# A change to a kernel

A Trainium2 kernel in Tile for eight cores. Each change is traced through the code before it is run; then its result is given, and at the end why.

## The inputs

From the reference program:

~~~python
kernel_name = 'mk_macaron_d1_jaxref_r8_7b21a2'
_drawn_inputs = setup_float32
def setup_float32(seed: int=0):
    np.random.seed(seed)
    _w = jnp.asarray
    def _L0_attn_setup():
        import jax, jax.numpy as jnp
        import numpy as np
        HIDDEN = 256
        N_HEADS = 16
        N_KV_HEADS = 4
        HEAD_DIM = 128
        THETA = 10000.0
        MASK_NEG = -2.3819763e+38
        def apply_rotary_emb(x, theta=THETA):
            B, S, H, D = x.shape
            half = D // 2
            freqs = 1.0 / theta ** (jnp.arange(0, D, 2, dtype=jnp.float32) / D)
            ang = jnp.arange(S, dtype=jnp.float32)[:, None] * freqs[None, :]
            cos = jnp.cos(ang)[None, :, None, :]
            sin = jnp.sin(ang)[None, :, None, :]
            xf = x.astype(jnp.float32)
            x1, x2 = (xf[..., :half], xf[..., half:])
            real = x1 * cos - x2 * sin
            imag = x1 * sin + x2 * cos
            return jnp.concatenate([real, imag], axis=-1).astype(x.dtype)
        key = jax.random.key(0)
        k1, k2, k3 = jax.random.split(key, 3)
        B, S = (2, 256)
        lim_qkv = 1.0 / np.sqrt(HIDDEN)
        lim_o = 1.0 / np.sqrt(N_HEADS * HEAD_DIM)
        x = jax.random.normal(k1, (B, S, HIDDEN), dtype=jnp.float32)
        Wqkv = jax.random.uniform(k2, (HIDDEN, (N_HEADS + 2 * N_KV_HEADS) * HEAD_DIM), minval=-lim_qkv, maxval=lim_qkv, dtype=jnp.float32)
        Wo = jax.random.uniform(k3, (N_HEADS * HEAD_DIM, HIDDEN), minval=-lim_o, maxval=lim_o, dtype=jnp.float32)
        return {'x': x, 'Wqkv': Wqkv, 'Wo': Wo}
    _L0_attn_in = _L0_attn_setup()
    def _L0_ffn_setup():
        import jax, jax.numpy as jnp
        import numpy as np
        B, T, D, F, E, K = (2, 128, 256, 96, 16, 2)
        key = jax.random.key(0)
        k0, k1, k2, k3, k4 = jax.random.split(key, 5)
        scale = 0.02
        return {'x': jax.random.normal(k0, (B, T, D), dtype=jnp.float32), 'router_w': jax.random.normal(k1, (D, E), dtype=jnp.float32) * scale, 'gate_w': jax.random.normal(k2, (E, D, F), dtype=jnp.float32) * scale, 'up_w': jax.random.normal(k3, (E, D, F), dtype=jnp.float32) * scale, 'down_w': jax.random.normal(k4, (E, F, D), dtype=jnp.float32) * scale}
    _L0_ffn_in = _L0_ffn_setup()
    _d = {'L0_attn_x': _L0_attn_in['x'], 'L0_attn_Wqkv': _L0_attn_in['Wqkv'], 'L0_attn_Wo': _L0_attn_in['Wo'], 'L0_ffn_router_w': _L0_ffn_in['router_w'], 'L0_ffn_gate_w': _L0_ffn_in['gate_w'], 'L0_ffn_up_w': _L0_ffn_in['up_w'], 'L0_ffn_down_w': _L0_ffn_in['down_w']}
    _x0 = _d['L0_attn_x']
    _d['L0_attn_x'] = jax.random.normal(jax.random.fold_in(jax.random.key(0), 1), (4, 512, 256), dtype=_x0.dtype)
    del _x0
    return _d
def setup_float32(seed=0):
    import zlib
    import numpy as np
    out = dict(_drawn_inputs(seed))
    spreads = {}
    factors = {'L0_ffn_router_w': 8.0,
     'L0_ffn_gate_w': 7.789,
     'L0_ffn_up_w': 7.719,
     'L0_ffn_down_w': 7.69}
    for name, (base, spread) in spreads.items():
        noise = np.random.default_rng([zlib.crc32(name.encode()), seed]).standard_normal(out[name].shape)
        drawn = base * np.exp(spread * noise) if base else spread * noise
        out[name] = jnp.asarray(drawn.astype(out[name].dtype))
    for name, factor in factors.items():
        out[name] = (out[name] * factor).astype(out[name].dtype)
    return out
def setup_inputs():
    return {k: jnp.asarray(v).astype(jnp.bfloat16) for k, v in setup_float32(0).items()}
~~~

## The kernel

This version passes the check below.

~~~python
import numpy as np
import ml_dtypes
from concourse import mybir, bass
from concourse.libnrt import PhysicalAddress
import concourse.replica_groups as rg
dt = mybir.dt
A = mybir.ActivationFunctionType
OP = mybir.AluOpType
F32, F16, BF = dt.float32, dt.float16, dt.bfloat16
PSUM = bass.MemoryType.PSUM
ENG = mybir.EngineType
def input_shard_spec():
    return {"L0_attn_x": (("core_a", "core_b"), None, None)}
def _tables():
    half = 64
    fr = 1.0 / 10000.0 ** (np.arange(0, 128, 2, dtype=np.float64) / 128)
    cs = np.zeros((2, 128, 2, 256), np.float32)
    bias = np.zeros((2, 128, 2), np.float32)
    for h in range(2):
        pos = np.concatenate([h * 128 + np.arange(128), (3 - h) * 128 + np.arange(128)])
        ang = (pos[None, :].astype(np.float32) * fr[:, None].astype(np.float32)).astype(np.float64)
        c, s = np.cos(ang), np.sin(ang)
        cs[h, :half, 0] = c
        cs[h, half:, 0] = c
        cs[h, :half, 1] = -s
        cs[h, half:, 1] = s
        bias[h, :, 0] = 0.0 if h == 1 else -1e30
        bias[h, :, 1] = 0.0 if h == 0 else -1e30
    sel = np.zeros((32, 4, 128), np.float32)
    for j in range(4):
        for p in range(128):
            e = 4 * j + p // 32
            sel[e, j, p] = 0.25
            sel[16 + e, j, p] = 0.25
    perm = np.zeros((128, 128), np.float32)
    for d in range(128):
        perm[(d + 64) % 128, d] = 1.0
    return (cs.astype(ml_dtypes.bfloat16), bias, sel.astype(np.float16), np.eye(128, dtype=np.float16),
            perm.astype(ml_dtypes.bfloat16))
def kernel(tc, ins, outs):
    nc = tc.nc
    x = ins["L0_attn_x"]
    wqkv_d, wo_d = ins["L0_attn_Wqkv"], ins["L0_attn_Wo"]
    rw_d, gw_d, uw_d, dw_d = (ins["L0_ffn_" + n] for n in ("router_w", "gate_w", "up_w", "down_w"))
    out = outs[0]
    cs_n, bias_n, sel_n, id_n, perm_n = _tables()
    cs_d = nc.inline_tensor(cs_n, name="rope_cs")
    bias_d = nc.inline_tensor(bias_n, name="part_bias")
    sel_d = nc.inline_tensor(sel_n, name="sel_tab")
    perm_d = nc.inline_tensor(perm_n, name="perm_tab")
    id_d = nc.inline_tensor(id_n, name="ident_tab")
    from contextlib import ExitStack
    with ExitStack() as es:
        cst = es.enter_context(tc.tile_pool(name="cst", bufs=1))
        sm = es.enter_context(tc.tile_pool(name="sm", bufs=4))
        wk = es.enter_context(tc.tile_pool(name="wk", bufs=3))
        ps = es.enter_context(tc.tile_pool(name="ps", bufs=6, space=PSUM))
        pa = es.enter_context(tc.tile_pool(name="pa", bufs=1, space=PSUM))
        gw = cst.tile([128, 2, 1536], BF, name="gw")
        uw = cst.tile([128, 2, 1536], BF, name="uw")
        def load_gu(eng, w, wd, j, k):
            eng.dma_start(out=w[:, k, j * 384:(j + 1) * 384].rearrange("d (e f) -> d e f", e=4),
                          in_=wd[4 * j:4 * j + 4, k * 128:(k + 1) * 128, :].rearrange("e d f -> d e f"))
        pid = nc.sync.partition_id()
        hh = pid % 2
        xb = cst.tile([128, 2, 256], BF, name="xb")
        nc.sync.dma_start(out=xb[:, 0, :], in_=x[0, bass.ds(hh * 128, 128), :])
        nc.sync.dma_start(out=xb[:, 1, :], in_=x[0, bass.ds((3 - hh) * 128, 128), :])
        ident = cst.tile([128, 128], F16, name="ident")
        nc.scalar.dma_start(out=ident[:], in_=id_d[:])
        load_gu(nc.scalar, gw, gw_d, 0, 0)
        load_gu(nc.scalar, gw, gw_d, 0, 1)
        load_gu(nc.scalar, uw, uw_d, 0, 0)
        load_gu(nc.scalar, uw, uw_d, 0, 1)
        rw = cst.tile([128, 2, 16], BF, name="rw")
        nc.sync.dma_start(out=rw[:], in_=rw_d.rearrange("(k p) e -> p k e", p=128))
        sel = cst.tile([32, 4, 128], F16, name="sel")
        nc.sync.dma_start(out=sel[:], in_=sel_d[:])
        for j in range(1, 4):
            for (w, wd) in ((gw, gw_d), (uw, uw_d)):
                for k in range(2):
                    load_gu(nc.sync, w, wd, j, k)
        dw = cst.tile([128, 12, 256], BF, name="dw")
        nc.sync.dma_start(out=dw[:].rearrange("p (j c) d -> p j c d", c=3),
                          in_=dw_d.rearrange("e f d -> (e f) d").rearrange("(j p c) d -> p j c d", j=4, c=3))
        wqkv = cst.tile([128, 2, 3072], BF, name="wqkv")
        wsrc = wqkv_d.rearrange("(k p) f -> p k f", p=128)
        nc.sync.dma_start(out=wqkv[:, :, 2048:3072], in_=wsrc[:, :, 2048:3072])
        cs = cst.tile([128, 2, 256], BF, name="cs")
        nc.sync.dma_start(out=cs[:], in_=cs_d[bass.ds(hh, 1)].rearrange("o p a t -> (o p) a t"))
        pb = cst.tile([128, 2], F32, name="pb")
        nc.sync.dma_start(out=pb[:], in_=bias_d[bass.ds(hh, 1)].rearrange("o p a -> (o p) a"))
        perm = cst.tile([128, 128], BF, name="perm")
        nc.sync.dma_start(out=perm[:], in_=perm_d[:])
        nc.sync.dma_start(out=wqkv[:, :, 0:2048], in_=wsrc[:, :, 0:2048])
        wo = cst.tile([128, 16, 256], BF, name="wo")
        nc.sync.dma_start(out=wo[:], in_=wo_d.rearrange("(h p) d -> p h d", p=128))
        nhalf = cst.tile([128, 1], F32, name="nhalf")
        nc.gpsimd.memset(nhalf[:], -0.5)
        dmy = cst.tile([128, 1], F32, name="dmy")
        nc.scalar.activation(dmy[:], nhalf[:], A.Silu)
        gat = [cst.tile([128, 8, 256], BF, name="gat%d" % t) for t in range(2)]
        for t in range(2):
            nc.gpsimd.memset(gat[t][:], 0.0)
        kv = cst.tile([128, 2056], BF, name="kv")
        kvp = cst.tile([128, 2056], BF, name="kvp")
        kT = kv[:, 0:1024].rearrange("p (g t) -> p g t", g=4)
        vA = kv[:, 1024:2056].rearrange("p (t g d) -> p t g d", t=2, g=4)
        kTp = kvp[:, 0:1024].rearrange("p (g t) -> p g t", g=4)
        vAp = kvp[:, 1024:2056].rearrange("p (t g d) -> p t g d", t=2, g=4)
        for t in range(2):
            nc.vector.memset(vA[:, t, :, 128:129], 1.0)
        def mm(tag="mm", shape=(128, 512), d=F32, name="mm"):
            return ps.tile(list(shape), d, name=name, tag="mm")
        def tsl(t):
            return slice(t * 128, (t + 1) * 128)
        def ln(xin):
            st = sm.tile([128, 6], F32, name="st")
            nc.vector.bn_stats(st[:], xin)
            mv = sm.tile([128, 2], F32, name="mv")
            nc.vector.bn_aggr(mv[:], st[:])
            ve = sm.tile([128, 1], F32, name="ve")
            nc.vector.tensor_scalar(ve[:], mv[:, 1:2], 1e-5, None, OP.add)
            rs = sm.tile([128, 1], F32, name="rs")
            nc.gpsimd.tensor_tensor(rs[:], ve[:], nhalf[:], op=OP.pow)
            hi = wk.tile([128, 256], F16, name="hi")
            nc.vector.tensor_scalar(hi[:], xin, mv[:, 0:1], rs[:], OP.subtract, OP.mult)
            return mv, rs, hi
        def tpose(src, xT, t, cp):
            tp = mm(shape=(128, 2, 128), d=F16, name="tp")
            for k in range(2):
                nc.tensor.transpose(tp[:, k], src[:, k * 128:(k + 1) * 128], ident[:])
            cp(xT[:, :, tsl(t)], tp[:])
        class Moe:
            def __init__(self, nm):
                self.xT = cst.tile([128, 2, 256], F16, name="xT" + nm)
                self.lT = cst.tile([128, 2, 256], F16, name="lT" + nm)
                self.cT = cst.tile([32, 256], F16, name="cT" + nm)
                self.cb = cst.tile([128, 4, 256], F32, name="cb" + nm)
                self.hs = [cst.tile([128, 2, 256], F16, name="h%d%s" % (p, nm)) for p in range(6)]
                self.gu = {}
                self.su = {}
                self.l = {}
            def ln_hi(self, xin, t):
                self.l[t] = (xin,) + ln(xin)
            def t_hi(self, t):
                tpose(self.l[t][3], self.xT, t, nc.vector.tensor_copy)
            def lo(self, t):
                xin, mv, rs, hi = self.l[t]
                xn = wk.tile([128, 256], F32, name="xn")
                nc.vector.tensor_scalar(xn[:], xin, mv[:, 0:1], rs[:], OP.subtract, OP.mult)
                lo = wk.tile([128, 256], F16, name="lo")
                nc.vector.tensor_tensor(lo[:], xn[:], hi[:], op=OP.subtract)
                tpose(lo, self.lT, t, nc.scalar.copy)
            def router(self, t):
                lg = mm(shape=(128, 16), name="lg")
                i = 0
                for src in (self.xT, self.lT):
                    for k in range(2):
                        nc.tensor.matmul(lg[:], src[:, k, tsl(t)], rw[:, k], start=i == 0, stop=i == 3)
                        i += 1
                m8 = sm.tile([128, 8], F32, name="m8")
                nc.vector.max(m8[:], lg[:])
                nm_ = sm.tile([128, 1], F32, name="nmid")
                nc.vector.tensor_scalar(nm_[:], m8[:, 0:1], m8[:, 1:2], -0.5, OP.add, OP.mult)
                th = sm.tile([128, 16], F32, name="th")
                nc.scalar.activation(th[:], lg[:], A.Tanh, bias=nm_[:])
                mk = sm.tile([128, 16], F32, name="mk")
                nc.vector.tensor_scalar(mk[:], lg[:], m8[:, 1:2], None, OP.is_ge)
                c = sm.tile([128, 16], F32, name="c")
                nc.vector.scalar_tensor_tensor(c[:], th[:], 1.0, mk[:], OP.add, OP.mult)
                ch = sm.tile([128, 32], F16, name="ch")
                nc.vector.tensor_copy(ch[:, 0:16], c[:])
                nc.vector.tensor_tensor(ch[:, 16:32], c[:], ch[:, 0:16], op=OP.subtract)
                self.l[t] = ch
            def ctr(self, t):
                ct = mm(shape=(32, 128), d=F16, name="ct")
                nc.tensor.transpose(ct[:], self.l[t][:], ident[:])
                nc.vector.tensor_copy(self.cT[:, tsl(t)], ct[:])
            def cbm(self):
                for jj in range(2):
                    cp = mm(shape=(128, 2, 256), name="cp")
                    for i in range(2):
                        nc.tensor.matmul(cp[:, i], sel[:, 2 * jj + i], self.cT[:], start=True, stop=True)
                    nc.scalar.copy(self.cb[:, 2 * jj:2 * jj + 2], cp[:])
            def gum(self, p, cols=slice(0, 256)):
                if p not in self.gu:
                    self.gu[p] = (mm(shape=(128, 2, 256), name="gp"), mm(shape=(128, 2, 256), name="up"))
                gp, up = self.gu[p]
                for (acc, w) in ((gp, gw), (up, uw)):
                    for i in range(2):
                        j, c = divmod(2 * p + i, 3)
                        for k in range(2):
                            nc.tensor.matmul(acc[:, i, cols], w[:, k, j * 384 + c:j * 384 + c + 382:3],
                                             self.xT[:, k, cols], start=k == 0, stop=k == 1)
            def act(self, p):
                gp, up = self.gu[p]
                s = wk.tile([128, 2, 256], F32, name="s")
                nc.scalar.activation(s[:], gp[:], A.Silu)
                su = wk.tile([128, 2, 256], F32, name="su", bufs=6)
                nc.vector.tensor_tensor(su[:], s[:], up[:], op=OP.mult)
                self.su[p] = su
            def hm(self, p):
                j0, j1 = (2 * p) // 3, (2 * p + 1) // 3
                cb = self.cb[:, j0:j0 + 1].broadcast_to([128, 2, 256]) if j0 == j1 else self.cb[:, j0:j0 + 2]
                eng = nc.gpsimd if p in (0, 2, 3) else nc.vector
                eng.tensor_tensor(self.hs[p][:], self.su[p][:], cb, op=OP.mult)
            def down(self, y, t, prange, first, last):
                for p in prange:
                    for i in range(2):
                        nc.tensor.matmul(y[:], self.hs[p][:, i, tsl(t)], dw[:, 2 * p + i],
                                         start=(p == first and i == 0), stop=(p == last and i == 1))
        y0s = [None, None]
        def ytile(t):
            return pa.tile([128, 256], F32, name="y%d" % t)
        es.enter_context(tc.manual_schedule(engines={ENG.PE}))
        x1 = cst.tile([128, 2, 256], F32, name="x1")
        aT = cst.tile([128, 2, 256], F16, name="aT")
        m = Moe("a")
        for t in range(2):
            m.ln_hi(xb[:, t], t)
        for t in range(2):
            m.t_hi(t)
        def moe_rest(m, fin):
            m.gum(2); m.act(2)
            for t in range(2):
                m.ctr(t)
            m.gum(3); m.act(3)
            m.cbm()
            for p in range(4):
                m.hm(p)
            m.gum(4); m.act(4); m.hm(4)
            m.gum(5); m.act(5); m.hm(5)
            y0, y1 = ytile(0), ytile(1)
            m.down(y0, 0, range(0, 5), 0, 5)
            m.down(y1, 1, range(0, 4), 0, 5)
            m.down(y0, 0, [5], 0, 5)
            fin(0, y0)
            m.down(y1, 1, [4, 5], 0, 5)
            fin(1, y1)
        m.gum(0); m.act(0)
        for t in range(2):
            m.lo(t)
        m.gum(1); m.act(1)
        for t in range(2):
            m.router(t)
        lns = {}
        def fin1(t, y):
            nc.vector.tensor_tensor(x1[:, t], y[:], xb[:, t], op=OP.add)
            lns[t] = ln(x1[:, t])
        moe_rest(m, fin1)
        nc.scalar.activation(dmy[:], dmy[:], A.Exp)
        groups = [list(range(8))]
        def target(base, r):
            return PhysicalAddress.from_phys(rg.logical_to_physical_core_id(base + r))
        kraw = cst.tile([128, 4, 256], BF, name="kraw")
        for t in range(2):
            tpose(lns[t][2], aT, t, nc.vector.tensor_copy)
            kp = mm(shape=(128, 4, 128), name="kp")
            for g in range(4):
                for k in range(2):
                    c0 = 2048 + g * 128
                    nc.tensor.matmul(kp[:, g], wqkv[:, k, c0:c0 + 128], aT[:, k, tsl(t)], start=k == 0, stop=k == 1)
            nc.scalar.copy(kraw[:, :, tsl(t)], kp[:])
            vp = mm(shape=(128, 4, 128), name="vp")
            for k in range(2):
                nc.tensor.matmul(vp[:], aT[:, k, tsl(t)], wqkv[:, k, 2560:3072], start=k == 0, stop=k == 1)
            nc.scalar.copy(vA[:, t, :, 0:128], vp[:])
            rp = mm(shape=(128, 4, 128), name="rp")
            nc.tensor.matmul(rp[:], perm[:], kraw[:, :, tsl(t)], start=True, stop=True)
            kc = wk.tile([128, 4, 128], BF, name="kc")
            ks = wk.tile([128, 4, 128], BF, name="ks")
            nc.vector.tensor_tensor(kc[:], kraw[:, :, tsl(t)], cs[:, 0:1, tsl(t)].broadcast_to([128, 4, 128]), op=OP.mult)
            nc.vector.tensor_tensor(ks[:], rp[:], cs[:, 1:2, tsl(t)].broadcast_to([128, 4, 128]), op=OP.mult)
            nc.vector.tensor_tensor(kT[:, :, tsl(t)], kc[:], ks[:], op=OP.add)
        qTs = [cst.tile([128, 4, 256], BF, name="qT%d" % g) for g in range(4)]
        def qproj(g):
            raw = wk.tile([128, 4, 256], BF, name="raw", bufs=4)
            rot = wk.tile([128, 4, 256], BF, name="rot", bufs=4)
            for a in range(0, 4, 2):
                qp = mm(shape=(128, 2, 256), name="qp")
                for i in range(2):
                    for k in range(2):
                        c0 = g * 512 + (a + i) * 128
                        nc.tensor.matmul(qp[:, i], wqkv[:, k, c0:c0 + 128], aT[:, k], start=k == 0, stop=k == 1)
                nc.scalar.copy(raw[:, a:a + 2], qp[:])
            nc.sync.dma_start(out=rot[0:64], in_=raw[64:128])
            nc.sync.dma_start(out=rot[64:128], in_=raw[0:64])
            qc = wk.tile([128, 4, 256], BF, name="qc")
            qs = wk.tile([128, 4, 256], BF, name="qs")
            nc.vector.tensor_tensor(qc[:], raw[:], cs[:, 0:1].broadcast_to([128, 4, 256]), op=OP.mult)
            nc.vector.tensor_tensor(qs[:], rot[:], cs[:, 1:2].broadcast_to([128, 4, 256]), op=OP.mult)
            nc.vector.tensor_tensor(qTs[g][:], qc[:], qs[:], op=OP.add)
        for g in range(4):
            qproj(g)
        atT = cst.tile([128, 16, 256], BF, name="atT")
        ob = cst.tile([128, 2, 256], BF, name="ob")
        SC = 128.0 ** -0.5
        with tc.collective(replica_groups=groups, shared_outs=[kvp[:], gat[0][:], gat[1][:]], sems=3) as cc:
            for arm in tc.SwitchCoreId([ENG.Pool], n=128):
                me = arm.logical % 8
                d = target(arm.logical - me, me ^ 1)
                cc.remote_dma(out_ap=kvp[:], in_ap=kv[:], pid=d.pnc, routing_id=d.rid,
                              dma_engine_mask=rg.get_dma_mask_from_physical(arm.pa.phys, d.phys),
                              remote_sem=cc.sems[0])
            cc.wait_inc(cc.sems[0], 16, acquire=[kvp[:]])
            BL = [(kT, vA, 0, 0, True, None), (kT, vA, 0, 1, False, None), (kT, vA, 1, 1, True, None),
                  (kTp, vAp, 0, 0, False, 0), (kTp, vAp, 0, 1, False, None), (kTp, vAp, 1, 1, False, 1)]
            pts, ans = {}, {}
            def S(g, n):
                kk, vv, bi, t, diag, bcol = BL[n]
                sp = mm(shape=(128, 4, 128), name="sp")
                nc.tensor.matmul(sp[:], kk[:, g, tsl(bi)], qTs[g][:, :, tsl(t)], start=True, stop=True)
                pt = wk.tile([128, 4, 128], BF, name="pt", bufs=14)
                if bcol is None:
                    nc.scalar.activation(pt[:], sp[:], A.Exp, scale=SC)
                else:
                    nc.scalar.activation(pt[:], sp[:], A.Exp, scale=SC, bias=pb[:, bcol:bcol + 1])
                if diag:
                    nc.gpsimd.affine_select(out=pt[:], in_=pt[:], pattern=[[0, 4], [1, 128]],
                                            compare_op=OP.is_ge, fill=0.0, base=0, channel_multiplier=-1)
                pts[g, n] = pt
            def AV(g, t, jp):
                if jp == 0:
                    ans[g, t] = wk.tile([128, 4, 128], F16, name="an", bufs=4)
                an = ans[g, t]
                ns = [n for n in range(6) if BL[n][3] == t]
                op = mm(shape=(128, 2, 129), name="op")
                for j in range(2):
                    for i, n in enumerate(ns):
                        nc.tensor.matmul(op[:, j], pts[g, n][:, 2 * jp + j], BL[n][1][:, BL[n][2], g],
                                         start=i == 0, stop=i == len(ns) - 1)
                rl = sm.tile([128, 2, 1], F32, name="rl")
                nc.vector.reciprocal(rl[:], op[:, :, 128:129])
                nc.vector.tensor_tensor(an[:, 2 * jp:2 * jp + 2], op[:, :, 0:128],
                                        rl[:].broadcast_to([128, 2, 128]), op=OP.mult)
            def T(g, t):
                tp = mm(shape=(128, 4, 128), d=F16, name="tp2")
                for j in range(4):
                    nc.tensor.transpose(tp[:, j], ans[g, t][:, j], ident[:])
                (nc.vector.tensor_copy if t == 0 else nc.scalar.copy)(atT[:, 4 * g:4 * g + 4, tsl(t)], tp[:])
            yo = {}
            def O(t, hs):
                if t not in yo:
                    yo[t] = ytile(t)
                for h in hs:
                    nc.tensor.matmul(yo[t][:], atT[:, h, tsl(t)], wo[:, h], start=h == 0, stop=h == 15)
            for g in range(4):
                fill = [] if g == 0 else [lambda g=g: AV(g - 1, 0, 0), lambda g=g: AV(g - 1, 0, 1),
                                          lambda g=g: AV(g - 1, 1, 0), lambda g=g: T(g - 1, 0),
                                          lambda g=g: AV(g - 1, 1, 1)]
                for n in range(6):
                    S(g, n)
                    if n == 0 and g >= 2:
                        T(g - 2, 1)
                    if n < len(fill):
                        fill[n]()
            T(2, 1)
            AV(3, 0, 0)
            AV(3, 0, 1)
            O(0, range(0, 5))
            AV(3, 1, 0)
            AV(3, 1, 1)
            T(3, 0)
            O(0, range(5, 12))
            T(3, 1)
            O(0, range(12, 16))
            nc.scalar.activation(dmy[:], dmy[:], A.Silu)
            x2 = cst.tile([128, 2, 256], F32, name="x2")
            m = Moe("b")
            nc.vector.tensor_tensor(x2[:, 0], yo[0][:], x1[:, 0], op=OP.add)
            m.ln_hi(x2[:, 0], 0)
            O(1, range(0, 16))
            nc.vector.tensor_tensor(x2[:, 1], yo[1][:], x1[:, 1], op=OP.add)
            m.ln_hi(x2[:, 1], 1)
            m.t_hi(0)
            m.gum(0, tsl(0))
            m.gum(1, tsl(0))
            m.t_hi(1)
            m.gum(0, tsl(1)); m.act(0)
            for t in range(2):
                m.lo(t)
            m.gum(1, tsl(1)); m.act(1)
            for t in range(2):
                m.router(t)
            def fin2(t, y):
                nc.vector.tensor_tensor(ob[:, t], y[:], x2[:, t], op=OP.add)
                nc.vector.tensor_copy(gat[t][:, t], ob[:, t])
                for arm in tc.SwitchCoreId([ENG.Pool], n=128):
                    me = arm.logical % 8
                    base = arm.logical - me
                    if me == 0:
                        tot = 0
                        for r in range(1, 8):
                            mk = rg.get_dma_mask_from_physical(target(base, r).phys, arm.pa.phys)
                            tot += bin(mk).count("1")
                        cc.wait_inc(cc.sems[1 + t], tot, acquire=[gat[t][:]])
                    else:
                        d = target(base, 0)
                        mk = rg.get_dma_mask_from_physical(arm.pa.phys, d.phys)
                        b, h = me // 2, me % 2
                        cc.remote_dma(out_ap=gat[t][:, 2 * b + (h if t == 0 else 1 - h)], in_ap=ob[:, t],
                                      pid=d.pnc, routing_id=d.rid, dma_engine_mask=mk, remote_sem=cc.sems[1 + t])
                for i in range(2):
                    eng = nc.sync if i == 0 else nc.scalar
                    eng.dma_start(out=out.rearrange("b (k p) d -> p k b d", p=128)[:, 2 * t + i],
                                  in_=gat[t][:, i::2])
            moe_rest(m, fin2)
~~~

## The check

Each version is built for the chip and then run in the instruction-level simulator with its race detector on. The run must end, and the outputs must be finite and agree with the reference within bounds. A version can fail by a data race, a semaphore race, a deadlock, NaN or inf, wrong values, a read of memory that it has not written, or a refusal by the build. The simulator fills memory that was never written with NaN and refuses most reads of bytes that still belong to an earlier tile. Tile gives a tile its slot at its first write; tiles of one tag take their slots in the order in which the code first writes them, while other ready work may be reordered; a deadlock over slots is found when the kernel is built. The race detector takes semaphore waits and drains, with what follows from them, as order. Queue order serves between TensorE's matmuls and transposes, except in the row-tile case below; on another engine it does not order a compute instruction's write after an earlier compute instruction's read, whatever the distance. It also counts as data races, when nothing orders them, two engines on one PSUM bank and 32-partition quadrant, reads included; two matmuls from different row tiles of one tiling mode into one bank and quadrant; and two Pool instructions in which different Q7 cores both read or both write the same 16 partitions, the cores being counted from each operand's start partition. A wait on an engine's compute instruction covers its earlier compute instructions. Most reads of SBUF or PSUM bytes last written under another tensor's name are refused, padding included.

## Change 1, to the kernel above

~~~diff
--- before.py
+++ after.py
@@ -54,24 +54,23 @@
         cst = es.enter_context(tc.tile_pool(name="cst", bufs=1))
         sm = es.enter_context(tc.tile_pool(name="sm", bufs=4))
         wk = es.enter_context(tc.tile_pool(name="wk", bufs=3))
-        ps = es.enter_context(tc.tile_pool(name="ps", bufs=6, space=PSUM))
-        pa = es.enter_context(tc.tile_pool(name="pa", bufs=1, space=PSUM))
+        ps = es.enter_context(tc.tile_pool(name="ps", bufs=8, space=PSUM))
         gw = cst.tile([128, 2, 1536], BF, name="gw")
         uw = cst.tile([128, 2, 1536], BF, name="uw")
         def load_gu(eng, w, wd, j, k):
             eng.dma_start(out=w[:, k, j * 384:(j + 1) * 384].rearrange("d (e f) -> d e f", e=4),
                           in_=wd[4 * j:4 * j + 4, k * 128:(k + 1) * 128, :].rearrange("e d f -> d e f"))
-        pid = nc.sync.partition_id()
-        hh = pid % 2
-        xb = cst.tile([128, 2, 256], BF, name="xb")
-        nc.sync.dma_start(out=xb[:, 0, :], in_=x[0, bass.ds(hh * 128, 128), :])
-        nc.sync.dma_start(out=xb[:, 1, :], in_=x[0, bass.ds((3 - hh) * 128, 128), :])
         ident = cst.tile([128, 128], F16, name="ident")
         nc.scalar.dma_start(out=ident[:], in_=id_d[:])
         load_gu(nc.scalar, gw, gw_d, 0, 0)
-        load_gu(nc.scalar, gw, gw_d, 0, 1)
-        load_gu(nc.scalar, uw, uw_d, 0, 0)
-        load_gu(nc.scalar, uw, uw_d, 0, 1)
+        xb = cst.tile([128, 2, 256], BF, name="xb")
+        hh = nc.sync.partition_id() % 2
+        ha = nc.scalar.partition_id() % 2
+        nc.sync.dma_start(out=xb[:, 0, :], in_=x[0, bass.ds(hh * 128, 128), :])
+        nc.scalar.dma_start(out=xb[:, 1, :], in_=x[0, bass.ds((3 - ha) * 128, 128), :])
+        load_gu(nc.sync, gw, gw_d, 0, 1)
+        load_gu(nc.sync, uw, uw_d, 0, 0)
+        load_gu(nc.sync, uw, uw_d, 0, 1)
         rw = cst.tile([128, 2, 16], BF, name="rw")
         nc.sync.dma_start(out=rw[:], in_=rw_d.rearrange("(k p) e -> p k e", p=128))
         sel = cst.tile([32, 4, 128], F16, name="sel")
@@ -95,13 +94,11 @@
         nc.sync.dma_start(out=wqkv[:, :, 0:2048], in_=wsrc[:, :, 0:2048])
         wo = cst.tile([128, 16, 256], BF, name="wo")
         nc.sync.dma_start(out=wo[:], in_=wo_d.rearrange("(h p) d -> p h d", p=128))
-        nhalf = cst.tile([128, 1], F32, name="nhalf")
+        nhalf = cst.tile([128, 2], F32, name="nhalf")
         nc.gpsimd.memset(nhalf[:], -0.5)
         dmy = cst.tile([128, 1], F32, name="dmy")
-        nc.scalar.activation(dmy[:], nhalf[:], A.Silu)
+        nc.scalar.activation(dmy[:], nhalf[:, 0:1], A.Silu)
         gat = [cst.tile([128, 8, 256], BF, name="gat%d" % t) for t in range(2)]
-        for t in range(2):
-            nc.gpsimd.memset(gat[t][:], 0.0)
         kv = cst.tile([128, 2056], BF, name="kv")
         kvp = cst.tile([128, 2056], BF, name="kvp")
         kT = kv[:, 0:1024].rearrange("p (g t) -> p g t", g=4)
@@ -114,18 +111,23 @@
             return ps.tile(list(shape), d, name=name, tag="mm")
         def tsl(t):
             return slice(t * 128, (t + 1) * 128)
-        def ln(xin):
-            st = sm.tile([128, 6], F32, name="st")
-            nc.vector.bn_stats(st[:], xin)
-            mv = sm.tile([128, 2], F32, name="mv")
-            nc.vector.bn_aggr(mv[:], st[:])
-            ve = sm.tile([128, 1], F32, name="ve")
-            nc.vector.tensor_scalar(ve[:], mv[:, 1:2], 1e-5, None, OP.add)
-            rs = sm.tile([128, 1], F32, name="rs")
-            nc.gpsimd.tensor_tensor(rs[:], ve[:], nhalf[:], op=OP.pow)
+        def ln_a(xins):
+            n = len(xins)
+            mv = sm.tile([128, n, 2], F32, name="mv%d" % n)
+            for i, xin in enumerate(xins):
+                st = sm.tile([128, 6], F32, name="st")
+                nc.vector.bn_stats(st[:], xin)
+                nc.vector.bn_aggr(mv[:, i], st[:])
+            ve = sm.tile([128, n, 1], F32, name="ve%d" % n)
+            nc.vector.tensor_scalar(ve[:], mv[:, :, 1:2], 1e-5, None, OP.add)
+            rs = sm.tile([128, n, 1], F32, name="rs%d" % n)
+            nc.gpsimd.tensor_tensor(rs[:], ve[:], nhalf[:, 0:n].rearrange("p (n o) -> p n o", o=1), op=OP.pow)
+            return [(xin, mv[:, i, 0:1], rs[:, i]) for i, xin in enumerate(xins)]
+        def ln_b(l):
+            xin, mu, rs = l
             hi = wk.tile([128, 256], F16, name="hi")
-            nc.vector.tensor_scalar(hi[:], xin, mv[:, 0:1], rs[:], OP.subtract, OP.mult)
-            return mv, rs, hi
+            nc.vector.tensor_scalar(hi[:], xin, mu, rs, OP.subtract, OP.mult)
+            return l + (hi,)
         def tpose(src, xT, t, cp):
             tp = mm(shape=(128, 2, 128), d=F16, name="tp")
             for k in range(2):
@@ -141,42 +143,50 @@
                 self.gu = {}
                 self.su = {}
                 self.l = {}
-            def ln_hi(self, xin, t):
-                self.l[t] = (xin,) + ln(xin)
             def t_hi(self, t):
                 tpose(self.l[t][3], self.xT, t, nc.vector.tensor_copy)
             def lo(self, t):
-                xin, mv, rs, hi = self.l[t]
+                xin, mu, rs, hi = self.l[t]
                 xn = wk.tile([128, 256], F32, name="xn")
-                nc.vector.tensor_scalar(xn[:], xin, mv[:, 0:1], rs[:], OP.subtract, OP.mult)
+                nc.vector.tensor_scalar(xn[:], xin, mu, rs, OP.subtract, OP.mult)
                 lo = wk.tile([128, 256], F16, name="lo")
                 nc.vector.tensor_tensor(lo[:], xn[:], hi[:], op=OP.subtract)
-                tpose(lo, self.lT, t, nc.scalar.copy)
-            def router(self, t):
-                lg = mm(shape=(128, 16), name="lg")
-                i = 0
-                for src in (self.xT, self.lT):
-                    for k in range(2):
-                        nc.tensor.matmul(lg[:], src[:, k, tsl(t)], rw[:, k], start=i == 0, stop=i == 3)
-                        i += 1
-                m8 = sm.tile([128, 8], F32, name="m8")
-                nc.vector.max(m8[:], lg[:])
-                nm_ = sm.tile([128, 1], F32, name="nmid")
-                nc.vector.tensor_scalar(nm_[:], m8[:, 0:1], m8[:, 1:2], -0.5, OP.add, OP.mult)
-                th = sm.tile([128, 16], F32, name="th")
-                nc.scalar.activation(th[:], lg[:], A.Tanh, bias=nm_[:])
-                mk = sm.tile([128, 16], F32, name="mk")
-                nc.vector.tensor_scalar(mk[:], lg[:], m8[:, 1:2], None, OP.is_ge)
-                c = sm.tile([128, 16], F32, name="c")
+                self.lo_ = getattr(self, "lo_", {})
+                self.lo_[t] = lo
+            def t_lo(self, t):
+                tpose(self.lo_[t], self.lT, t, nc.scalar.copy)
+            def router(self, tl):
+                n = len(tl)
+                lg = mm(shape=(128, n, 16), name="lg")
+                for q, t in enumerate(tl):
+                    i = 0
+                    for src in (self.xT, self.lT):
+                        for k in range(2):
+                            nc.tensor.matmul(lg[:, q], src[:, k, tsl(t)], rw[:, k], start=i == 0, stop=i == 3)
+                            i += 1
+                m8 = sm.tile([128, n, 8], F32, name="m8_%d" % n)
+                for q in range(n):
+                    nc.vector.max(m8[:, q], lg[:, q])
+                ss = sm.tile([128, n, 1], F32, name="ss%d" % n)
+                nc.vector.tensor_tensor(ss[:], m8[:, :, 0:1], m8[:, :, 1:2], op=OP.add)
+                z = sm.tile([128, n, 16], F32, name="z%d" % n)
+                nc.vector.scalar_tensor_tensor(z[:], lg[:], 2.0, ss[:].broadcast_to([128, n, 16]), OP.mult, OP.subtract)
+                th = sm.tile([128, n, 16], F32, name="th%d" % n)
+                nc.scalar.activation(th[:], z[:], A.Tanh, scale=0.5)
+                mk = sm.tile([128, n, 16], F32, name="mk%d" % n)
+                nc.vector.tensor_tensor(mk[:], lg[:], m8[:, :, 1:2].broadcast_to([128, n, 16]), op=OP.is_ge)
+                c = sm.tile([128, n, 16], F32, name="c%d" % n)
                 nc.vector.scalar_tensor_tensor(c[:], th[:], 1.0, mk[:], OP.add, OP.mult)
-                ch = sm.tile([128, 32], F16, name="ch")
-                nc.vector.tensor_copy(ch[:, 0:16], c[:])
-                nc.vector.tensor_tensor(ch[:, 16:32], c[:], ch[:, 0:16], op=OP.subtract)
-                self.l[t] = ch
-            def ctr(self, t):
-                ct = mm(shape=(32, 128), d=F16, name="ct")
-                nc.tensor.transpose(ct[:], self.l[t][:], ident[:])
-                nc.vector.tensor_copy(self.cT[:, tsl(t)], ct[:])
+                ch = sm.tile([128, n, 32], F16, name="ch%d" % n)
+                nc.vector.tensor_copy(ch[:, :, 0:16], c[:])
+                nc.vector.tensor_tensor(ch[:, :, 16:32], c[:], ch[:, :, 0:16], op=OP.subtract)
+                for q, t in enumerate(tl):
+                    self.l[t] = ch[:, q]
+            def ctr(self):
+                ct = mm(shape=(32, 2, 128), d=F16, name="ct")
+                for t in range(2):
+                    nc.tensor.transpose(ct[:, t], self.l[t], ident[:])
+                nc.vector.tensor_copy(self.cT[:], ct[:].rearrange("p t q -> p (t q)"))
             def cbm(self):
                 for jj in range(2):
                     cp = mm(shape=(128, 2, 256), name="cp")
@@ -212,50 +222,57 @@
                                          start=(p == first and i == 0), stop=(p == last and i == 1))
         y0s = [None, None]
         def ytile(t):
-            return pa.tile([128, 256], F32, name="y%d" % t)
-        es.enter_context(tc.manual_schedule(engines={ENG.PE}))
+            return mm(shape=(128, 256), name="y%d" % t)
+        es.enter_context(tc.manual_schedule(engines={ENG.PE, ENG.DVE, ENG.Activation}))
         x1 = cst.tile([128, 2, 256], F32, name="x1")
         aT = cst.tile([128, 2, 256], F16, name="aT")
         m = Moe("a")
-        for t in range(2):
-            m.ln_hi(xb[:, t], t)
+        ls = ln_a([xb[:, 0], xb[:, 1]])
+        for t in range(2):
+            m.l[t] = ln_b(ls[t])
         for t in range(2):
             m.t_hi(t)
-        def moe_rest(m, fin):
-            m.gum(2); m.act(2)
-            for t in range(2):
-                m.ctr(t)
+        for t in range(2):
+            m.lo(t)
+        def moe_tail(m, fin):
             m.gum(3); m.act(3)
+            m.ctr()
+            m.gum(4); m.act(4)
             m.cbm()
-            for p in range(4):
+            m.gum(5)
+            for p in (0, 1, 2):
                 m.hm(p)
-            m.gum(4); m.act(4); m.hm(4)
-            m.gum(5); m.act(5); m.hm(5)
+            m.act(5)
+            for p in (3, 4, 5):
+                m.hm(p)
             y0, y1 = ytile(0), ytile(1)
             m.down(y0, 0, range(0, 5), 0, 5)
-            m.down(y1, 1, range(0, 4), 0, 5)
+            m.down(y1, 1, range(0, 3), 0, 5)
             m.down(y0, 0, [5], 0, 5)
             fin(0, y0)
-            m.down(y1, 1, [4, 5], 0, 5)
+            m.down(y1, 1, [3, 4, 5], 0, 5)
             fin(1, y1)
         m.gum(0); m.act(0)
         for t in range(2):
-            m.lo(t)
-        m.gum(1); m.act(1)
-        for t in range(2):
-            m.router(t)
+            m.t_lo(t)
+        m.gum(1)
+        m.router([0, 1])
+        m.act(1)
+        m.gum(2); m.act(2)
         lns = {}
         def fin1(t, y):
             nc.vector.tensor_tensor(x1[:, t], y[:], xb[:, t], op=OP.add)
-            lns[t] = ln(x1[:, t])
-        moe_rest(m, fin1)
-        nc.scalar.activation(dmy[:], dmy[:], A.Exp)
+            lns[t] = ln_b(ln_a([x1[:, t]])[0])
+        for t in range(2):
+            nc.gpsimd.memset(gat[t][:], 0.0)
+        moe_tail(m, fin1)
+        nc.scalar.activation(dmy[:], m.su[5][:, 0, 0:1], A.Exp, scale=0.0)
         groups = [list(range(8))]
         def target(base, r):
             return PhysicalAddress.from_phys(rg.logical_to_physical_core_id(base + r))
         kraw = cst.tile([128, 4, 256], BF, name="kraw")
         for t in range(2):
-            tpose(lns[t][2], aT, t, nc.vector.tensor_copy)
+            tpose(lns[t][3], aT, t, nc.vector.tensor_copy)
             kp = mm(shape=(128, 4, 128), name="kp")
             for g in range(4):
                 for k in range(2):
@@ -286,13 +303,16 @@
                 nc.scalar.copy(raw[:, a:a + 2], qp[:])
             nc.sync.dma_start(out=rot[0:64], in_=raw[64:128])
             nc.sync.dma_start(out=rot[64:128], in_=raw[0:64])
-            qc = wk.tile([128, 4, 256], BF, name="qc")
+            qc = wk.tile([128, 4, 256], BF, name="qc", bufs=4)
+            nc.vector.tensor_tensor(qc[:], raw[:], cs[:, 0:1].broadcast_to([128, 4, 256]), op=OP.mult)
+            return qc, rot
+        def qfin(g, qc, rot):
             qs = wk.tile([128, 4, 256], BF, name="qs")
-            nc.vector.tensor_tensor(qc[:], raw[:], cs[:, 0:1].broadcast_to([128, 4, 256]), op=OP.mult)
             nc.vector.tensor_tensor(qs[:], rot[:], cs[:, 1:2].broadcast_to([128, 4, 256]), op=OP.mult)
             nc.vector.tensor_tensor(qTs[g][:], qc[:], qs[:], op=OP.add)
-        for g in range(4):
-            qproj(g)
+        qq = [qproj(g) for g in range(4)]
+        qfin(0, *qq[0])
+        qfin(1, *qq[1])
         atT = cst.tile([128, 16, 256], BF, name="atT")
         ob = cst.tile([128, 2, 256], BF, name="ob")
         SC = 128.0 ** -0.5
@@ -351,6 +371,8 @@
                                           lambda g=g: AV(g - 1, 1, 1)]
                 for n in range(6):
                     S(g, n)
+                    if n == 5 and g < 2:
+                        qfin(g + 2, *qq[g + 2])
                     if n == 0 and g >= 2:
                         T(g - 2, 1)
                     if n < len(fill):
@@ -365,24 +387,28 @@
             O(0, range(5, 12))
             T(3, 1)
             O(0, range(12, 16))
-            nc.scalar.activation(dmy[:], dmy[:], A.Silu)
+            nc.scalar.activation(dmy[:], pts[3, 5][:, 0, 0:1], A.Silu, scale=0.0)
             x2 = cst.tile([128, 2, 256], F32, name="x2")
             m = Moe("b")
             nc.vector.tensor_tensor(x2[:, 0], yo[0][:], x1[:, 0], op=OP.add)
-            m.ln_hi(x2[:, 0], 0)
+            m.l[0] = ln_b(ln_a([x2[:, 0]])[0])
             O(1, range(0, 16))
+            m.t_hi(0)
+            m.lo(0)
+            m.gum(0, tsl(0))
             nc.vector.tensor_tensor(x2[:, 1], yo[1][:], x1[:, 1], op=OP.add)
-            m.ln_hi(x2[:, 1], 1)
-            m.t_hi(0)
-            m.gum(0, tsl(0))
+            m.l[1] = ln_b(ln_a([x2[:, 1]])[0])
+            m.t_lo(0)
             m.gum(1, tsl(0))
             m.t_hi(1)
+            m.router([0])
             m.gum(0, tsl(1)); m.act(0)
-            for t in range(2):
-                m.lo(t)
+            m.lo(1)
             m.gum(1, tsl(1)); m.act(1)
-            for t in range(2):
-                m.router(t)
+            m.t_lo(1)
+            m.gum(2)
+            m.router([1])
+            m.act(2)
             def fin2(t, y):
                 nc.vector.tensor_tensor(ob[:, t], y[:], x2[:, t], op=OP.add)
                 nc.vector.tensor_copy(gat[t][:, t], ob[:, t])
@@ -405,4 +431,4 @@
                     eng = nc.sync if i == 0 else nc.scalar
                     eng.dma_start(out=out.rearrange("b (k p) d -> p k b d", p=128)[:, 2 * t + i],
                                   in_=gat[t][:, i::2])
-            moe_rest(m, fin2)
+            moe_tail(m, fin2)
~~~

### Trace

1. The diff, hunk by hunk.
 - Pools: `pa` (two single-bank tags) goes, and `ps` rises from 6 to 8 slots.
 - Loads: xb half 1 moves to `nc.scalar` with a new `ha`. Three `load_gu` calls move to `nc.sync`.
 - `nhalf` becomes [128,2]. The `gat` memsets move to just before the first `moe_tail`.
 - `ln` splits into `ln_a` (one or two blocks, tags `mv1/2`, `ve1/2`, `rs1/2`) and `ln_b`.
 - `lo` splits into `lo` and `t_lo`. `router` takes a list of blocks. `ctr` makes one ct tile of (32,2,128).
 - `ytile` draws from tag "mm". `manual_schedule` now covers PE, DVE and Activation. `moe_tail` has a new order.
 - The table warm-ups read `m.su[5]` and `pts[3, 5]` with `scale=0.0`.
 - `qproj` splits off `qfin`, with `qc` at `bufs=4`. `qfin(2)` and `qfin(3)` run inside the attention loop.
 - The second MoE is re-ordered.

2. PSUM space. A tile is padded to one bank, so 8 slots make 8 banks, the same total as 6 + 2. Space fits exactly.

3. Do the y tiles, now in tag "mm", starve the eight slots, with three engines fixed in written order? Live tiles are counted along the written order.
 - First MoE: `gum(0)` holds 2, freed by `act(0)`. Then `gum(1)` 2 plus lg 1 gives 3. `gum(5)` holds 2 until `act(5)`, and then y0 and y1 make 2.
 - Attention: one sp, one op, one tp2, and late yo[0] and yo[1], so about 5 even with overlap.
 - Second MoE: yo[1] is live with gp/up of p=0 (3), and `x2[:, 1]` frees it. Then p=0 and p=1 hold 4, tp or lg makes 5. After `act(0)` and `act(1)`, `gum(2)` holds 2 and lg makes 3.

 The peak stays under 8, and each tile's last reader stands in the text before the ninth later tile needs its slot.

4. Can fixed order on DVE and Activation form a cycle? Each instruction there reads only what earlier text writes, so dependences between the three ordered engines all point backwards. Pool and the DMA queues feed them from earlier text too: `rs` after `ve`, `rot` after `raw`, hs after su and cb. The `S(0,3)` exp waits for the partner's kvp. That send needs the partner's kv, which is written before the collective and before its own S. In `fin2` the `nc.scalar` output DMA waits on core 0 for arrivals, but no Activation compute follows it, and other cores' sends do not depend on it. No cycle appears.

5. SBUF slots in the rings.
 - qc, raw and rot: four are live after `qq = [...]`, with 4 slots each; `qfin` frees them.
 - pt: while group g is written, up to 6 of its own plus at most 6 of g-1, the last of which `AV(g - 1, 1, 1)` frees at n=4. 12 ≤ 14.
 - su: six per MoE, 6 slots. The a-tiles are read by `hm` and the warm-up before b's first su.
 - an: at most 3 live of 4. hi and lo: two live of 3.
 - mv1 and rs1 are made four times in all, with 4 slots.

 Growth in space is 2 KiB for qc, plus the small sm tags. A rough sum of cst near 109 KB, wk near 80 KB and sm a few KB stays well under 208 KiB.

6. `ln_a` by shape. For n=2, `bn_aggr(mv[:, i], st[:])` writes [128,2] for i=0 and 1, so `mv[:, :, 1:2]` is fully written, [128,2,1]. `nhalf[:, 0:n]` rearranged is [128,n,1], and the memset fills both columns. Pool's `pow` has only SBUF operands, all from partition 0. `rs[:, i]` and `mv[:, i, 0:1]` are [128,1] fp32, and the Trainium skill's Vector page asks two pointer scalars to share a dtype, which they do. `lns[t][3]` is `hi` in the tuple (xin, mu, rs, hi).

7. Router arithmetic. z = 2·lg − (m1+m2), then tanh(0.5·z) = tanh(lg − (m1+m2)/2), which is what the `nmid` bias gave. `mk` compares lg with the second maximum broadcast to 16 columns. In z and mk only lg is in PSUM and the other input is in SBUF, inside the one-PSUM-input rule on the skill's PSUM page. `lg[:, q]` groups run one after another, four matmuls each, so the `start` of q=1 clears bits only after q=0 has finished, and data stays.

8. Overwritten state: does `router` replace `self.l[t]` before `lo` or `t_hi` reads it? In b: `t_hi(0)`, `lo(0)`, `t_lo(0)`, then `router([0])`. `t_hi(1)` and `lo(1)` read l[1] before `router([1])`. `lo_` is separate. In a both `lo` calls precede `router([0, 1])`. `ctr` comes after the last router, reads `ch[:, q]` as [128,32], and fills all of ct before the single copy to cT. The values survive.

9. Accumulations. y0 runs p 0–4 and then 5; y1 runs 0–2 and then 3,4,5. start and stop fall on p=0 and p=5. The interleaved groups are in separate banks. `gum(p, tsl)` halves are closed pairs on disjoint columns, read only by `act` after both halves. Sums are complete.

10. `qfin(2)` stands at g=0, n=5 and `qfin(3)` at g=1, n=5, before `S(2,0)` and `S(3,0)` read qTs[2] and qTs[3]. No read precedes its write.

11. The `gat` memset: can a peer's remote write come before it? It is still written ahead of `tc.collective(... shared_outs=[kvp[:], gat[0][:], gat[1][:]])`, and the sends come only in `fin2`, inside that block. How the collective signals readiness is not printed; the memset remains a traced write before it on the listed buffer.

12. Warm-ups. `m.su[5][:, 0, 0:1]` and `pts[3, 5][:, 0, 0:1]` are [128,1], written and finite. Zero times them gives exp(0) and silu(0). dmy's value is used nowhere else.

13. Loads. `(3 - ha)` is used only on `nc.scalar` and `hh` only on `nc.sync`, so each register expression stays on its own engine. Every slice of gw, uw and xb is still loaded once, with k=0 and k=1 of j=0 covered.

14. Weighing: nothing found is a certain or likely fault. The riskiest change is fixed DVE and Activation order with y tiles sharing "mm"; the count in step 3 peaks below 8 and closes it. Next is the moved `gat` memset, which stays before the collective opens. The forecast is that the version will pass.

Verdict before the run: it passes the check (chance of passing: 84 in 100).

### Result

The version passed the check.

## Why change 1 passed

A near version deadlocked:

~~~text
concourse.bass_interp.DeadlockException: Deadlock detected!
Tile qc_516 (needed by I-517, InstTensorTensor from kernel.py::307) is waiting for a slot of tag 'qc' (without tag= or offset=, a tile's tag is its name) of pool 'wk' (bufs=3); all of that tag's slots are held by qc_462, qc_480, qc_498.
If the tiles on a line above must be live at the same time, raise bufs= for their tag or give some of them another tag.
Core 0, ins I-519, InstTensorTensor from kernel.py::311 deadlocked waiting for instruction I-517, InstTensorTensor from kernel.py::307 to start in instruction I-519
[cut]
~~~

From that version to this one:

~~~diff
--- before.py
+++ after.py
@@ -304,5 +304,5 @@
             nc.sync.dma_start(out=rot[0:64], in_=raw[64:128])
             nc.sync.dma_start(out=rot[64:128], in_=raw[0:64])
-            qc = wk.tile([128, 4, 256], BF, name="qc")
+            qc = wk.tile([128, 4, 256], BF, name="qc", bufs=4)
             nc.vector.tensor_tensor(qc[:], raw[:], cs[:, 0:1].broadcast_to([128, 4, 256]), op=OP.mult)
             return qc, rot
~~~

Splitting `qproj` moves the reader that frees `qc` into `qfin`. `qq = [qproj(g) for g in range(4)]` writes four qc tiles before `qfin(0, *qq[0])` reads the first, so four must be live together. `ENG.DVE` is now in `manual_schedule`, so the fourth product cannot let `qfin(0)` go ahead of it. `name="qc", bufs=4` gives the fourth tile its own slot.

The near version lacks only that argument and falls back on the pool's `bufs=3`. Its message matches: qc_516, needed by I-517, waits while qc_462, qc_480 and qc_498 hold all the slots. I-519 is blocked behind I-517. It is likely the first `qs` product of `qfin(0)`, which precedes the add that would release qc_462.

The deciding rule is in the message: tiles live at the same time need as many slots. The code supplies the order. Before the change the add stood inside `qproj`, after its own `qc`, so three slots sufficed. The deadlock is found while building, so the near version gives no program and nothing reaches a chip.

The y tiles in tag "mm" also hold: in `Moe("b")` the pairs of p=0 and p=1 plus one transpose or logit tile make 5 of 8 slots.

The trace in hindsight. Step 5 decided it: "four are live after `qq = [...]`, with 4 slots each". That is exactly what the near run breaks.

Step 5 is false in one detail, "`qfin` frees them": raw is last read by the `qc` product and the two rot DMAs, inside `qproj`, so raw is not live after `qq` either; `qfin` reads only qc and rot. Step 3 is false in "before the ninth later tile needs its slot": with no older tile still live, a tile holding one of 8 slots leaves room for seven more, so the eighth is the first that can need it. The counts still hold: six tiles follow gp of p=0 before `act(0)` in the second MoE.

Step 11 left open how the collective signals readiness and said so; the pass settles that doubt for the simulator only.

To carry over. When a producer loop is split from its consumer on an engine whose order `manual_schedule` fixes, count the tiles written before the first releasing read and check that the tag's `bufs` is at least that number.
